# Rescheduling the FFN tail: split FFN products, earlier late layer norms, new PSUM placement and a batched final select

A Trainium2 kernel in Tile, reviewed for correctness before it was run.

## The reference

~~~python
import numpy as np
import jax
import jax.numpy as jnp
def _softmax(x, axis=-1):
    return jax.nn.softmax(x, axis=axis)
def _gelu(x):
    return jax.nn.gelu(x, approximate=True)
def _silu(x):
    return jax.nn.silu(x)
def _sigmoid(x):
    return jax.nn.sigmoid(x)
def _layernorm(x, axis=-1, eps=1e-05):
    m = jnp.mean(x, axis=axis, keepdims=True)
    v = jnp.var(x, axis=axis, keepdims=True)
    return (x - m) / jnp.sqrt(v + eps)
def _scatter_add(tgt, idx, src, axis=0):
    return tgt.at[idx].add(src)
def _segment_sum(src, seg, n):
    return jax.ops.segment_sum(src, seg, n)
kernel_name = 'mk_seq_preln_d1_jaxref_r8_61decb'
def setup_inputs(seed: int=0):
    np.random.seed(seed)
    _w = jnp.asarray
    def _L0_attn_setup():
        import jax, jax.numpy as jnp
        import numpy as np
        import math
        NH, NKV, D = (32, 8, 128)
        def _alibi_slopes(n):
            cp2 = 2 ** math.floor(math.log2(n))
            base = 2.0 ** (-8.0 / cp2)
            slopes = base ** np.arange(1, cp2 + 1, dtype=np.float32)
            if cp2 != n:
                extra_base = 2.0 ** (-4.0 / cp2)
                extra = extra_base ** np.arange(1, 1 + 2 * (n - cp2), 2, dtype=np.float32)
                slopes = np.concatenate([slopes, extra])
            return slopes.astype(np.float32)
        key = jax.random.key(seed)
        k1, k2, k3 = jax.random.split(key, 3)
        B, S, H = (4, 128, 512)
        qkv_out = NH * D + 2 * NKV * D
        return {'hidden_states': jax.random.normal(k1, (B, S, H), jnp.float32) * 0.02, 'w_qkv': jax.random.normal(k2, (H, qkv_out), jnp.float32) * 0.02, 'w_o': jax.random.normal(k3, (NH * D, H), jnp.float32) * 0.02}
    _L0_attn_in = _L0_attn_setup()
    def _L0_ffn_setup():
        import jax, jax.numpy as jnp
        import numpy as np
        IN_F = 512
        OUT_F = 512
        N_CLUSTERS = 64
        THRESHOLD = 0.01
        TEMPERATURE = 0.1
        BATCH, SEQ = (4, 256)
        key = jax.random.key(seed)
        k1, k2, k3, k4, k5 = jax.random.split(key, 5)
        s = 1.0 / np.sqrt(IN_F)
        return {'input': jax.random.normal(k1, (BATCH, SEQ, IN_F), dtype=jnp.float32), 'weight': jax.random.normal(k2, (OUT_F, IN_F), dtype=jnp.float32) * s, 'bias': jax.random.uniform(k3, (OUT_F,), dtype=jnp.float32, minval=-s, maxval=s), 'centroids': jax.random.normal(k4, (N_CLUSTERS, IN_F), dtype=jnp.float32) * s, 'assignments': jax.random.randint(k5, (OUT_F,), 0, N_CLUSTERS, dtype=jnp.int32)}
    _L0_ffn_in = _L0_ffn_setup()
    _d = {'L0_attn_hidden_states': _L0_attn_in['hidden_states'], 'L0_attn_w_qkv': _L0_attn_in['w_qkv'], 'L0_attn_w_o': _L0_attn_in['w_o'], 'L0_ffn_weight': _L0_ffn_in['weight'], 'L0_ffn_bias': _L0_ffn_in['bias'], 'L0_ffn_centroids': _L0_ffn_in['centroids'], 'L0_ffn_assignments': _L0_ffn_in['assignments']}
    _x0 = _d['L0_attn_hidden_states']
    _d['L0_attn_hidden_states'] = jax.random.normal(jax.random.fold_in(jax.random.key(seed), 1), (8, 256, 512), dtype=_x0.dtype)
    del _x0
    return _d
def reference(L0_attn_hidden_states, L0_attn_w_qkv, L0_attn_w_o, L0_ffn_weight, L0_ffn_bias, L0_ffn_centroids, L0_ffn_assignments):
    def _L0_attn_ref(hidden_states, w_qkv, w_o):
        import jax, jax.numpy as jnp
        import numpy as np
        import math
        NH, NKV, D = (32, 8, 128)
        def _alibi_slopes(n):
            cp2 = 2 ** math.floor(math.log2(n))
            base = 2.0 ** (-8.0 / cp2)
            slopes = base ** np.arange(1, cp2 + 1, dtype=np.float32)
            if cp2 != n:
                extra_base = 2.0 ** (-4.0 / cp2)
                extra = extra_base ** np.arange(1, 1 + 2 * (n - cp2), 2, dtype=np.float32)
                slopes = np.concatenate([slopes, extra])
            return slopes.astype(np.float32)
        B, S, H = hidden_states.shape
        G = NH // NKV
        scale = D ** (-0.5)
        qkv = hidden_states @ w_qkv
        q = qkv[..., :NH * D].reshape(B, S, NKV, G, D)
        k = qkv[..., NH * D:NH * D + NKV * D].reshape(B, S, NKV, D)
        v = qkv[..., NH * D + NKV * D:].reshape(B, S, NKV, D)
        scores = jnp.einsum('bqhgd,bkhd->bhgqk', q, k) * scale
        slopes = jnp.asarray(_alibi_slopes(NH)).reshape(NKV, G)
        pos = jnp.arange(S)
        rel = pos[:, None] - pos[None, :]
        sqrt_dist = jnp.sqrt(jnp.maximum(rel, 0).astype(jnp.float32))
        bias = -slopes[:, :, None, None] * sqrt_dist
        bias = jnp.where(rel[None, None] >= 0, bias, -jnp.inf)
        attn = jax.nn.softmax(scores + bias[None], axis=-1)
        out = jnp.einsum('bhgqk,bkhd->bqhgd', attn, v).reshape(B, S, NH * D)
        return out @ w_o
    def _L0_ffn_ref(input, weight, bias, centroids, assignments):
        import jax, jax.numpy as jnp
        import numpy as np
        IN_F = 512
        OUT_F = 512
        N_CLUSTERS = 64
        THRESHOLD = 0.01
        TEMPERATURE = 0.1
        BATCH, SEQ = (4, 256)
        shape = input.shape
        x = input.reshape(-1, shape[-1])
        dots = jax.nn.softmax(x @ centroids.T / TEMPERATURE, axis=-1)
        hits = dots > THRESHOLD
        query_sel = jnp.any(hits, axis=1)
        cluster_sel = jnp.any(hits, axis=0)
        row_sel = cluster_sel[assignments]
        dense = x @ weight.T + bias
        out = jnp.where(query_sel[:, None] & row_sel[None, :], dense, jnp.zeros((), dense.dtype))
        return out.reshape(*shape[:-1], -1)
    x = L0_attn_hidden_states
    x = x + _L0_attn_ref(_layernorm(x, axis=-1), L0_attn_w_qkv, L0_attn_w_o)
    x = x + _L0_ffn_ref(_layernorm(x, axis=-1), L0_ffn_weight, L0_ffn_bias, L0_ffn_centroids, L0_ffn_assignments)
    return x
_drawn_inputs = setup_inputs
def setup_inputs(seed=0):
    import zlib
    import numpy as np
    out = dict(_drawn_inputs(seed))
    spreads = {}
    factors = {'L0_ffn_bias': 3.354}
    for name, (base, spread) in spreads.items():
        noise = np.random.default_rng([zlib.crc32(name.encode()), seed]).standard_normal(out[name].shape)
        drawn = base * np.exp(spread * noise) if base else spread * noise
        out[name] = jnp.asarray(drawn.astype(out[name].dtype))
    for name, factor in factors.items():
        out[name] = (out[name] * factor).astype(out[name].dtype)
    return out
~~~

## The kernel before

This version passed the check below.

~~~python
import math
from contextlib import ExitStack
import numpy as np
import concourse.bass as bass
import concourse.bacc as bacc
import concourse.tile as tile
from concourse import mybir
from concourse.bass import ts
from concourse.bass_utils import run_bass_kernel_spmd
from concourse.masks import make_identity
from concourse._compat import with_exitstack
F32 = mybir.dt.float32
I32 = mybir.dt.int32
AF = mybir.ActivationFunctionType
ALU = mybir.AluOpType
AX = mybir.AxisListType
PSUM = bass.MemoryType.PSUM
B, S, H = 8, 256, 512
NH, NKV, D = 32, 8, 128
G = NH // NKV
NCL = 64
P = 128
NC_H = H // P
PT_TOK = 2 * S
NPAIR = B // 2
TPP = PT_TOK // P
NT = B * S // P
EPS = 1e-5
THRESHOLD = 0.01
TEMPERATURE = 0.1
MASKED = 3.0e38
X2_BUFS = 8
def alibi_slopes(n):
    base = 2.0 ** (-8.0 / n)
    return [float(s) for s in base ** np.arange(1, n + 1, dtype=np.float32)]
def sqrt_distances():
    k = np.arange(P)[:, None]
    q = np.arange(S)[None, :]
    d = np.where(q >= k, np.sqrt(np.maximum(q - k, 0).astype(np.float32)), np.float32(MASKED))
    return np.ascontiguousarray(d.astype(np.float32))
@with_exitstack
def block_kernel(
    ctx: ExitStack,
    tc: tile.TileContext,
    x: bass.AP,
    w_qkv: bass.AP,
    w_o: bass.AP,
    w_ffn_t: bass.AP,
    ffn_bias: bass.AP,
    centroids_t: bass.AP,
    assignments: bass.AP,
    dist: bass.AP,
    out: bass.AP,
):
    nc = tc.nc
    xf = x.flatten_outer_dims()
    of = out.flatten_outer_dims()
    slopes = alibi_slopes(NH)
    ctx.enter_context(tc.manual_schedule())
    const = ctx.enter_context(tc.tile_pool(name="const", bufs=1))
    wpool = ctx.enter_context(tc.tile_pool(name="w", bufs=1))
    work = ctx.enter_context(tc.tile_pool(name="work", bufs=1))
    small = ctx.enter_context(tc.tile_pool(name="small", bufs=4))
    dram = ctx.enter_context(tc.tile_pool(name="dram", bufs=4, space=bass.MemoryType.DRAM))
    p_acc = ctx.enter_context(tc.tile_pool(name="p_acc", bufs=3, space=PSUM))
    p_long = ctx.enter_context(tc.tile_pool(name="p_long", bufs=1, space=PSUM))
    p_sc = ctx.enter_context(tc.tile_pool(name="p_sc", bufs=2, space=PSUM))
    p_tp = ctx.enter_context(tc.tile_pool(name="p_tp", bufs=1, space=PSUM))
    x2_hbm = [dram.tile([PT_TOK, H], F32, tag=f"x2_hbm{p}", name=f"x2_hbm{p}", bufs=1) for p in range(NPAIR - 2)]
    y_hbm = [dram.tile([PT_TOK, H], F32, tag=f"y_hbm{p}", name=f"y_hbm{p}", bufs=1) for p in range(NPAIR - 2)]
    alibi_hbm = [dram.tile([P, G * S], F32, tag=f"al_hbm{kv}", name=f"al_hbm{kv}", bufs=1) for kv in range(NKV)]
    sub = ALU.subtract
    gp, ve = nc.gpsimd.tensor_tensor, nc.vector.tensor_tensor
    def a_side(raw, s1, s2, s4):
        return dict(A11=raw[0], A12=raw[1], A21=raw[2], A22=raw[3], S1=s1, S2=s2, S3=raw[2], S4=s4)
    def b_side(raw, t1, t2, t4):
        return dict(B11=raw[0], B12=raw[1], B21=raw[2], B22=raw[3], T1=t1, T2=t2, T3=raw[1], T4=t4)
    def a_sums(tt, a, which="S1 S2 S3 S4"):
        for s in which.split():
            if callable(a[s]):
                a[s] = a[s]()
            if s == "S1":
                tt(a["S1"], a["A21"], a["A22"], ALU.add)
            elif s == "S2":
                tt(a["S2"], a["S1"], a["A11"], sub)
            elif s == "S3":
                tt(a["S3"], a["A11"], a["A21"], sub)
            else:
                tt(a["S4"], a["A12"], a["S2"], sub)
    def b_sums(tt, b, which="T1 T2 T3 T4"):
        for s in which.split():
            if callable(b[s]):
                b[s] = b[s]()
            if s == "T1":
                tt(b["T1"], b["B12"], b["B11"], sub)
            elif s == "T2":
                tt(b["T2"], b["B22"], b["T1"], sub)
            elif s == "T3":
                tt(b["T3"], b["B22"], b["B12"], sub)
            else:
                tt(b["T4"], b["B21"], b["T2"], sub)
    FACTORS = {1: ("A11", "B11"), 2: ("A12", "B21"), 3: ("S4", "B22"), 4: ("A22", "T4"),
               5: ("S1", "T1"), 6: ("S2", "T2"), 7: ("S3", "T3")}
    def strassen(name, tag, a, b, pairs, c, n):
        ps = {}
        def product(i, bank, first):
            mms = pairs(a[FACTORS[i][0]], b[FACTORS[i][1]])
            for j, (cols, lhsT, rhs) in enumerate(mms):
                nc.tensor.matmul(bank[:, cols], lhsT=lhsT, rhs=rhs, start=first and j == 0,
                                 stop=j == len(mms) - 1, skip_group_check=True)
        def like(bank, x):
            return bank[:, :n] if len(x.shape) == 2 else bank[:, :n].rearrange("p (e t) -> p e t", e=x.shape[1])
        def step(i):
            if i in (1, 5):
                pool, t = (p_long, tag) if i == 1 else (p_acc, "acc")
                ps[i] = pool.tile([P, 512], F32, tag=t, name=f"ps_{name}{'ac'[i == 5]}")
            if i in (1, 6, 7, 4):
                product(i, ps[1], i == 1)
                x = c[{1: 0, 6: 1, 7: 3, 4: 2}[i]]
                nc.scalar.copy(x, like(ps[1], x))
            elif i == 2:
                bank = p_acc.tile([P, 512], F32, tag="acc", name=f"ps_{name}b")
                product(2, bank, True)
                nc.vector.tensor_add(c[0], c[0], like(bank, c[0]))
            elif i == 5:
                product(5, ps[5], True)
                nc.vector.tensor_add(c[3], c[3], like(ps[5], c[3]))
            else:
                product(3, ps[5], False)
                nc.vector.tensor_add(c[1], c[1], like(ps[5], c[1]))
        return step
    x2 = {}
    def load_x2(t):
        x2[t] = work.tile([P, H], F32, tag="x2", name=f"x2_{t}", bufs=X2_BUFS)
        nc.sync.dma_start(x2[t], xf[ts(t, P), :])
    xn_sb = {}
    wv, wk, wq, wo = {}, {}, {}, {}
    HH = H // 2
    def load_wv(p, half, behind=None):
        w = wpool.tile([P, NC_H, 512], F32, tag="wv", name="wv")
        if behind is not None:
            nc.gpsimd.tensor_copy(w[:, 0, :1], behind[:, 0, :1])
        nc.sync.dma_start(
            w, w_qkv[:, (NH + NKV) * D + half * 512 : (NH + NKV) * D + (half + 1) * 512]
            .rearrange("(c p) n -> p c n", p=P))
        wv[p, half] = [w[:, 2 * k : 2 * k + 2, ts(m, HH)] for m in range(2) for k in range(2)]
    def load_w_ffn():
        w = wpool.tile([P, NC_H, H + NCL], F32, tag="wv", name="w_ffn")
        nc.sync.dma_start(w[:, :, :H], w_ffn_t.rearrange("(c p) n -> p c n", p=P))
        nc.sync.dma_start(w[:, :, H:], centroids_t.rearrange("(c p) n -> p c n", p=P))
        return w
    def load_wk(p, j):
        w = wpool.tile([P, NC_H, 2 * D], F32, tag="wk", name="wk")
        nc.sync.dma_start(
            w, w_qkv[:, (NH + 2 * j) * D : (NH + 2 * j + 2) * D].rearrange("(c p) n -> p c n", p=P))
        wk[p, j] = [w[:, 2 * k : 2 * k + 2, ts(m, D)] for m in range(2) for k in range(2)]
    def sum_weights(tt, blocks, at, n, which="S1 S2 S3 S4"):
        s = wpool.tile([P, 3, 2, n], F32, tag="e_t", name="e_t")
        blocks[at] = a_side(blocks[at], *(s[:, j] for j in range(3)))
        a_sums(tt, blocks[at], which)
    def load_wq(g):
        kv = g % NKV
        w = wpool.tile([P, NC_H, G * D], F32, tag="wq", name="wq", bufs=2)
        nc.sync.dma_start(
            w, w_qkv[:, kv * G * D : (kv + 1) * G * D].rearrange("(c p) n -> p c n", p=P))
        v = w.rearrange("p (k c) (e m d) -> p k c e m d", k=2, e=2, m=2)
        s = [lambda n=n, b=b: wpool.tile([P, 2, 2, D], F32, tag=f"wq_{n}", name=f"wq_{n}", bufs=b)
             for n, b in (("s1", 2), ("s2", 1), ("s4", 1))]
        wq[g] = a_side([v[:, k, :, :, m, :] for m in range(2) for k in range(2)], *s)
    def load_wo(g):
        kv = g % NKV
        w = wpool.tile([P, 2, 2, 2, HH], F32, tag="wo", name="wo", bufs=2)
        nc.sync.dma_start(
            w.rearrange("p e k n c -> p (e k) (n c)"),
            w_o[kv * G * D : (kv + 1) * G * D, :].rearrange("(h p) n -> p h n", p=P))
        t = [lambda n=n, b=b: wpool.tile([P, 2, HH], F32, tag=f"wo_{n}", name=f"wo_{n}", bufs=b)
             for n, b in (("t1", 2), ("t2", 1), ("t4", 1))]
        wo[g] = b_side([w[:, :, k, n, :] for k in range(2) for n in range(2)], *t)
    for i in range(TPP):
        load_x2(i)
    load_wk(0, 0)
    load_wq(0)
    eps = const.tile([P, 1], F32, name="eps")
    nc.gpsimd.memset(eps, EPS)
    ones = const.tile([P, P], F32, name="ones")
    nc.gpsimd.memset(ones, 1.0)
    ident = const.tile([P, P], F32, name="ident")
    make_identity(nc, ident)
    dist_sb = const.tile([P, S], F32, name="dist_sb")
    nc.gpsimd.dma_start(dist_sb, dist)
    hits_any = const.tile([P, NCL], F32, name="hits_any")
    nc.vector.memset(hits_any, 0.0)
    bias_bc = const.tile([P, H], F32, name="bias_bc")
    def norm_stats(*tiles):
        n = len(tiles)
        mv = small.tile([P, 2, 2], F32, tag="mv", name="mv", bufs=2)[:, :n]
        for j, t in enumerate(tiles):
            stats = small.tile([P, 6], F32, tag="stats", name=f"stats_{t}")
            nc.vector.bn_stats(stats, x2[t])
            nc.vector.bn_aggr(mv[:, j], stats)
        return mv, tiles
    def norm_root(found):
        mv, tiles = found
        rstd = small.tile([P, 2], F32, tag="rstd", name="rstd", bufs=2)[:, : len(tiles)]
        nc.scalar.activation(rstd, mv[:, :, 1], AF.Sqrt, bias=eps)
        return mv, tiles, rstd
    def norm_scale(found):
        mv, tiles, rstd = found
        nc.vector.reciprocal(rstd, rstd)
        shift = small.tile([P, 2], F32, tag="shift", name="shift", bufs=2)[:, : len(tiles)]
        nc.vector.scalar_tensor_tensor(shift, mv[:, :, 0], -1.0, rstd, ALU.mult, ALU.mult)
        return tiles, rstd, shift
    def norm_write(found, tags=("xn", "xn")):
        tiles, rstd, shift = found
        for j, t in enumerate(tiles):
            xn = xn_sb[t] = work.tile([P, H], F32, tag=tags[j], name=f"xn_{t}", bufs=2)
            nc.scalar.activation(xn, x2[t], AF.Identity, bias=shift[:, j : j + 1], scale=rstd[:, j : j + 1])
    def normalise(found, tags=("xn", "xn")):
        norm_write(norm_scale(norm_root(found)), tags)
    def transpose_into(dst, xn, t, tp=None, copy=nc.scalar.copy):
        if tp is None:
            tp = p_tp.tile([P, 512], F32, tag="tp", name=f"tpx_{t}")
        for c in range(NC_H):
            nc.tensor.transpose(tp[:, ts(c, P)], xn[:, ts(c, P)], ident)
        copy(dst, tp.rearrange("p (c q) -> p c q", c=NC_H))
    xT = {}
    xB = {}
    def norm_tile(p, i, **kw):
        if i == 0:
            xT[p] = work.tile([P, NC_H, PT_TOK], F32, tag="xT", name="xT", bufs=2)
        t = p * TPP + i
        transpose_into(xT[p][:, :, ts(i, P)], xn_sb[t], t, **kw)
    def sum_x(p, which):
        if p in xB:
            b_sums(ve, xB[p], which)
            return
        s = work.tile([P, 3, 2, S], F32, tag="xT_t", name="xT_t")
        xB[p] = b_side([xT[p][:, 2 * k : 2 * k + 2, ts(n, S)] for k in range(2) for n in range(2)],
                       *(s[:, j] for j in range(3)))
        b_sums(ve, xB[p], which)
    kT_sb, qT_sb, v_sb = {}, {}, {}
    def project_v(p, half, i):
        if i == 0:
            v_sb[p, half] = work.tile([P, TPP, 512], F32, tag="v", name="v", bufs=2)
        v = v_sb[p, half]
        return strassen("v", "aw", wv[p, half], xB[p],
                        lambda w, x: [(slice(0, HH), x[:, c, ts(i, P)], w[:, c, :]) for c in range(2)],
                        [v[:, n * 2 + i, ts(m, HH)] for m in range(2) for n in range(2)], HH)
    def project_k(p, j):
        kT = kT_sb[p, j] = work.tile([P, 2, PT_TOK], F32, tag="kT", name="kT", bufs=2)
        return strassen("k", "aw", wk[p, j], xB[p],
                        lambda w, x: [(slice(0, S), w[:, c, :], x[:, c, :]) for c in range(2)],
                        [kT[:, m, ts(n, S)] for m in range(2) for n in range(2)], S)
    def project_q(g):
        qT = qT_sb[g] = work.tile([P, G, PT_TOK], F32, tag="qT", name="qT", bufs=2)
        v = qT.rearrange("p (e m) t -> p e m t", m=2)
        return strassen("q", "aq", wq[g], xB[g // NKV],
                        lambda w, x: [(ts(e, S), w[:, c, e, :], x[:, c, :]) for e in range(2) for c in range(2)],
                        [v[:, :, m, ts(n, S)] for m in range(2) for n in range(2)], 512)
    bias_sb = {}
    def alibi_bias(g):
        p, kv = divmod(g, NKV)
        t = bias_sb[g] = work.tile([P, G, S], F32, tag="alibi", name="alibi", bufs=2)
        if p == 0:
            for h in range(G):
                nc.gpsimd.tensor_scalar(t[:, h, :], dist_sb, -slopes[kv * G + h], None, ALU.mult)
            nc.sync.dma_start(alibi_hbm[kv], t.rearrange("p h q -> p (h q)"))
        else:
            nc.sync.dma_start(t.rearrange("p h q -> p (h q)"), alibi_hbm[kv])
    K0, K1 = G * S, G * P
    J0, J1 = K0 // 32, K1 // 32
    s_sb, inv_sb, bc_sb = {}, {}, {}
    def scores(u, i):
        g, bb = divmod(u, 2)
        qT, kT = qT_sb[g], kT_sb[g // NKV, g % NKV // 2][:, g % 2, :]
        t0 = bb * S
        bias = bias_sb[g]
        if i == 0:
            s_sb[u] = work.tile([P, K0 + K1], F32, tag="s", name="s", bufs=3)
        s = s_sb[u]
        sc = p_sc.tile([P, 512], F32, tag="sc", name="sc")
        if i < 2:
            hh = 2 * i
            nc.tensor.matmul(sc, lhsT=kT[:, t0 : t0 + P], rhs=qT[:, hh : hh + 2, t0 : t0 + S],
                             start=True, stop=True)
            nc.vector.scalar_tensor_tensor(
                s[:, hh * S : (hh + 2) * S], sc, D ** -0.5,
                bias[:, hh : hh + 2, :].rearrange("p h q -> p (h q)"), ALU.mult, ALU.add)
        else:
            nc.tensor.matmul(sc, lhsT=kT[:, t0 + P : t0 + S], rhs=qT[:, :, t0 + P : t0 + S],
                             start=True, stop=True)
            nc.vector.scalar_tensor_tensor(
                s[:, K0:].rearrange("p (h q) -> p h q", h=G), sc.rearrange("p (h q) -> p h q", h=G),
                D ** -0.5, bias[:, :, :P], ALU.mult, ALU.add)
    def over_keys(s, r, which, op):
        a, b = which * J0, 2 * J0 + which * J1
        first, second = r[:, a : a + J0], r[:, b : b + J1]
        nc.vector.tensor_reduce(first, s[:, :K0].rearrange("p (j q) -> p j q", q=32), AX.X, op, apply_transpose=True)
        nc.vector.tensor_reduce(second, s[:, K0:].rearrange("p (j q) -> p j q", q=32), AX.X, op, apply_transpose=True)
        late = first.rearrange("p (h i) -> p h i", h=G)[:, :, 4:8]
        nc.vector.tensor_tensor(late, late, second.rearrange("p (h i) -> p h i", h=G), op)
    def over_quadrants(u, r, has_max, has_sum):
        lo, hi = (0 if has_max else J0), (2 * J0 if has_sum else J0)
        tp = p_tp.tile([P, 512], F32, tag="tp", name="tp_r")
        nc.tensor.transpose(tp[:hi, :P], r[:, :hi], ident)
        row = small.tile([2 * J0, 32], F32, tag="row", name="row", bufs=2)
        for on, a, op in ((has_max, 0, ALU.max), (has_sum, J0, ALU.add)):
            if on:
                nc.vector.tensor_reduce(row[a : a + J0], tp[a : a + J0, :P].rearrange("j (c q) -> j q c", q=32),
                                        AX.X, op)
        if has_sum:
            nc.vector.reciprocal(row[J0:], row[J0:])
        hbm = dram.tile([2 * J0, 32], F32, tag="row_hbm", name="row_hbm")
        nc.sync.dma_start(hbm[lo:hi], row[lo:hi])
        for on, i in ((has_max, 0), (has_sum, 1)):
            if on:
                if i == 0 or u == 0:
                    bc_sb[u] = work.tile([P, 2, G, S], F32, tag="bc", name="bc")
                to = bc_sb[min(u, NU - 1)][:, i if u < NU else 0]
                if i == 1:
                    inv_sb[u - 1] = to
                nc.sync.dma_start(to.rearrange("p h q -> p (h q)"),
                                  hbm[ts(i, J0)].rearrange("j q -> (j q)").partition_broadcast(P))
    def subtract_max(u, i):
        s, mx = s_sb[u], bc_sb[u][:, 0]
        if i == 0:
            k0 = s[:, :K0].rearrange("p (h q) -> p h q", h=G)
            gp(k0, k0, mx, sub)
        else:
            k1 = s[:, K0:].rearrange("p (h q) -> p h q", h=G)
            ve(k1, k1, mx[:, :, P:], sub)
    o_sb = {}
    def attend(u, e):
        g, bb = divmod(u, 2)
        p, kv = divmod(g, NKV)
        v = v_sb[p, kv // 4]
        vc = ts(kv % 4, D)
        i0 = bb * 2
        pT, inv = s_sb[u], inv_sb[u]
        if e == 0:
            oT = work.tile([P, 2, 2, 2, P], F32, tag="oT", name="oT")
            o_s = work.tile([P, 3, 2, P], F32, tag="o_s", name="o_s")
            o_sb[u] = oT, a_side([oT[:, :, k, m, :] for m in range(2) for k in range(2)],
                                 *(o_s[:, j] for j in range(3)))
        oT = o_sb[u][0]
        hh = 2 * e
        av = p_acc.tile([P, 512], F32, tag="acc", name="av")
        av3 = av.rearrange("p (h q) -> p h q", h=2)
        nc.tensor.matmul(av, lhsT=v[:, i0, vc], rhs=pT[:, hh * S : (hh + 2) * S], start=True, stop=False)
        nc.tensor.matmul(av3[:, :, P:S], lhsT=v[:, i0 + 1, vc],
                         rhs=pT[:, K0 + hh * P : K0 + (hh + 2) * P].rearrange("p (h q) -> p h q", h=2),
                         start=False, stop=True)
        ve(oT[:, e].rearrange("p k m q -> p k (m q)"), av3, inv[:, hh : hh + 2, :], ALU.mult)
    late_adds = []
    def project_out(u):
        direct = u == NU - 1
        g, bb = divmod(u, 2)
        a, b = o_sb[u][1], wo[g]
        t = g // NKV * TPP + bb * 2
        c11, c12, c21, c22 = (x2[t + m][:, ts(n, HH)] for m in range(2) for n in range(2))
        snap = None if direct else work.tile([P, 3, HH], F32, tag="snap", name="snap")
        ps = {}
        def product(i, bank, first):
            x, y = a[FACTORS[i][0]], b[FACTORS[i][1]]
            for e in range(2):
                nc.tensor.matmul(bank[:, :HH], lhsT=x[:, e, :], rhs=y[:, e, :], start=first and e == 0,
                                 stop=e == 1, skip_group_check=True)
        def step(i):
            if i in (1, 6, 7, 4):
                if i == 1:
                    ps[1] = p_long.tile([P, 512], F32, tag="aw", name="ps_oa")
                product(i, ps[1], i == 1)
                if i == 4:
                    nc.vector.tensor_add(c21, c21, ps[1][:, :HH])
                else:
                    j, c = {1: (0, c11), 6: (1, c12), 7: (2, c22)}[i]
                    if direct:
                        nc.vector.tensor_add(c, c, ps[1][:, :HH])
                        return
                    nc.scalar.copy(snap[:, j], ps[1][:, :HH])
                    late_adds.append((c, snap[:, j]))
            elif i == 2:
                bank = p_acc.tile([P, 512], F32, tag="acc", name="ps_ob")
                product(2, bank, True)
                nc.vector.tensor_add(c11, c11, bank[:, :HH])
            else:
                if i == 5:
                    ps[5] = p_acc.tile([P, 512], F32, tag="acc", name="ps_oc")
                product(i, ps[5], i == 5)
                c = c22 if i == 5 else c12
                nc.vector.tensor_add(c, c, ps[5][:, :HH])
        return step
    def flush_adds():
        for c, s in late_adds:
            gp(c, c, s, ALU.add)
        late_adds.clear()
    y_sb, xnT_sb, stores = {}, {}, []
    def ffn_transpose(t, tag="xnT", **kw):
        xnT_sb[t] = work.tile([P, NC_H, P], F32, tag=tag, name=f"xnT_{tag}")
        transpose_into(xnT_sb[t], xn_sb[t], t, **kw)
    ffn_sb = {}
    SPLIT = (1, 2, 3)
    def ffn_product(t, w, at, n, bank, chunks=range(NC_H)):
        for c in chunks:
            nc.tensor.matmul(bank[:, :n], lhsT=xnT_sb[t][:, c, :], rhs=w[:, c, at : at + n],
                             start=c == 0, stop=c == NC_H - 1)
    def ffn_logits_product(t, w_ffn):
        lg = p_sc.tile([P, 512], F32, tag="sc", name="lg")
        ffn_product(t, w_ffn, H, NCL, lg)
        ffn_sb[t] = lg[:, :NCL]
    def ffn_dense(t, w_ffn, chunks=range(NC_H)):
        if 0 in chunks:
            y_sb[t] = [p_acc.tile([P, 512], F32, tag="acc", name="ps_f")]
        ffn_product(t, w_ffn, 0, H, y_sb[t][0], chunks)
    def ffn_both(t, w_ffn):
        second = p_sc.tile([P, 512], F32, tag="sc", name="ps_lg")
        ffn_product(t, w_ffn, HH, HH + NCL, second)
        first = p_acc.tile([P, 512], F32, tag="acc", name="ps_f")
        ffn_product(t, w_ffn, 0, HH, first)
        ffn_sb[t] = second[:, HH : HH + NCL]
        y_sb[t] = [first[:, :HH], second[:, :HH]]
    def ffn_max(t):
        lg = ffn_sb[t]
        nmax = small.tile([P, 1], F32, tag="cmax", name="cmax")
        nc.vector.tensor_reduce(nmax, lg, AX.X, ALU.max, negate=True)
        nc.vector.tensor_scalar(nmax, nmax, 1.0 / TEMPERATURE, None, ALU.mult)
        ffn_sb[t] = lg, nmax
    def ffn_exp(t, e=None):
        lg, nmax = ffn_sb[t]
        if e is None:
            e = small.tile([P, NCL], F32, tag="e", name="e", bufs=3)
        esum = small.tile([P, 1], F32, tag="esum", name="esum")
        nc.scalar.activation(e, lg, AF.Exp, bias=nmax, scale=1.0 / TEMPERATURE, accum_out=esum)
        ffn_sb[t] = e, esum
    def ffn_bias_add(t, y=None):
        if y is None:
            y = work.tile([P, H], F32, tag="y", name="y", bufs=2)
        n = H // len(y_sb[t])
        for h, ps in enumerate(y_sb[t]):
            nc.vector.tensor_add(y[:, ts(h, n)], ps, bias_bc[:, ts(h, n)])
        y_sb[t] = y
    def ffn_hits(t):
        e, esum = ffn_sb[t]
        nc.vector.reciprocal(esum, esum)
        nc.vector.tensor_scalar(e, e, esum, THRESHOLD, ALU.mult, ALU.is_gt)
        nc.vector.tensor_tensor(hits_any, hits_any, e, ALU.max)
    def ffn_qsel(t):
        qsel = small.tile([P, 1], F32, tag="qsel", name="qsel")
        nc.vector.tensor_reduce(qsel, ffn_sb[t][0], AX.X, ALU.max)
        ffn_sb[t] = qsel
    def ffn_end(t):
        p, i = divmod(t, TPP)
        y, qsel = y_sb[t], ffn_sb[t]
        if t in SPLIT:
            nc.vector.tensor_scalar(y, y, qsel, None, ALU.mult)
        else:
            nc.vector.scalar_tensor_tensor(y, y, qsel, x2[t], ALU.mult, ALU.add)
        if p < NPAIR - 2:
            stores.append((y_hbm[p][ts(i, P), :], y))
            stores.append((x2_hbm[p][ts(i, P), :], x2[t]))
    NG = NPAIR * NKV
    NU = 2 * NG
    SPP = 2 * NKV
    onehot = const.tile([NCL, H], F32, name="onehot")
    def load_assignments():
        asg = work.tile([NCL, H], I32, tag="y", name="asg", bufs=2)
        nc.sync.dma_start(asg, assignments.partition_broadcast(NCL))
        return asg
    def onehot_of_columns(asg):
        wrap = work.tile([NCL, H], F32, tag="y", name="wrap", bufs=2)
        nc.vector.tensor_copy(onehot, asg)
        nc.vector.tensor_scalar(wrap, onehot, 0.0, float(NCL), ALU.is_lt, ALU.mult)
        nc.vector.tensor_add(onehot, onehot, wrap)
        nc.vector.tensor_scalar(onehot, onehot, 0.0, float(NCL - 1), ALU.max, ALU.min)
        cid_i = const.tile([NCL, 1], I32, name="cid_i")
        nc.gpsimd.iota(cid_i, pattern=[[0, 1]], base=0, channel_multiplier=1)
        cid = const.tile([NCL, 1], F32, name="cid")
        nc.vector.tensor_copy(cid, cid_i)
        nc.vector.tensor_scalar(onehot, onehot, cid, None, ALU.is_equal)
    warm = small.tile([P, 1], F32, tag="qsel", name="warm")
    nc.scalar.activation(warm, eps, AF.Sqrt)
    tp1 = p_sc.tile([P, 512], F32, tag="sc", name="tpx_1")
    tp2 = p_sc.tile([P, 512], F32, tag="sc", name="tpx_2")
    for i in range(14):
        nc.tensor.matmul(tp1[:, :P], lhsT=ones, rhs=ones, start=True, stop=True)
    found01 = norm_stats(0, 1)
    normalise(found01)
    found23 = norm_stats(2, 3)
    norm_tile(0, 0)
    sum_x(0, "")
    found23 = norm_root(found23)
    norm_tile(0, 1, tp=tp1, copy=nc.vector.tensor_copy)
    norm_write(norm_scale(found23), tags=("y", "y"))
    alibi_bias(0)
    sum_weights(gp, wk, (0, 0), D, "S1")
    load_wv(0, 0, wk[0, 0]["S1"])
    a_sums(gp, wk[0, 0], "S2 S3 S4")
    a_sums(gp, wq[0], "S1 S2")
    load_wq(1)
    load_wo(0)
    nc.sync.dma_start(bias_bc, ffn_bias.partition_broadcast(P))
    k, q = project_k(0, 0), project_q(0)
    k(1)
    norm_tile(0, 2, tp=tp2, copy=nc.vector.tensor_copy)
    norm_tile(0, 3)
    k(2)
    sum_x(0, "T1 T2 T3 T4")
    a_sums(gp, wq[0], "S3 S4")
    q(1), q(2), k(6), k(7), k(5), k(4), k(3)
    sum_weights(ve, wv, (0, 0), HH)
    q(6), q(7), q(5), q(4), q(3)
    a_sums(gp, wq[1], "S1 S2 S3")
    w_ffn = None
    y_late = None
    back = []
    last = NT - TPP
    first_late = last - TPP
    found = None
    for u in range(NU + 2):
        g, bb = divmod(u, 2)
        p, kv = divmod(g, NKV)
        slot = u % SPP
        own, old, out_ = u < NU, 0 < u <= NU, u >= 2
        more_q, more_p = own and g + 1 < NG, own and p + 1 < NPAIR
        r = small.tile([P, 2 * (J0 + J1)], F32, tag="r", name="r", bufs=2) if own or old else None
        nothing = lambda i: None
        if own:
            scores(u, 0)
            scores(u, 1)
        flush_adds()
        if bb == 0 and g >= 1:
            b_sums(gp, wo[g - 1], "T2 T4")
        if 0 < u < NU:
            subtract_max(u - 1, 0)
        e, qq = nothing, nothing
        if own and slot in (0, 1, 8, 9):
            e = project_v(p, slot // 8, bb)
        elif own and slot in (3, 7, 11):
            e = project_k(p, (slot + 1) // 4)
        elif more_p and slot == 15:
            e = project_k(p + 1, 0)
        if more_q:
            if bb == 0:
                q = project_q(g + 1)
            qq = q
        ww = {}
        def w(*steps):
            for i in steps:
                if out_:
                    if i == 1:
                        ww[0] = project_out(u - 2)
                    ww[0](i)
        t_ffn = None
        if own and 3 <= slot < 7 and 0 < p < NPAIR - 1:
            t_ffn = (p - 1) * TPP + slot - 3
        if u >= NU - 2:
            t_ffn = first_late + u - (NU - 2)
        def f(part):
            if t_ffn is not None:
                if part == 0:
                    ffn_transpose(t_ffn)
                elif part == 1:
                    ffn_both(t_ffn, w_ffn)
                    ffn_max(t_ffn)
                    ffn_exp(t_ffn)
                elif part == 2:
                    ffn_bias_add(t_ffn, y_late[:, t_ffn % TPP, :] if t_ffn >= first_late else None)
                else:
                    ffn_hits(t_ffn)
                    ffn_qsel(t_ffn)
                    ffn_end(t_ffn)
        t_norm = None
        if more_p and slot in (10, 11):
            t_norm = (p + 1) * TPP + 2 * (slot - 10)
        elif own and p > 0 and slot in (2, 4) and p < NPAIR - 1:
            t_norm = (p - 1) * TPP + slot - 2
        elif u in (NU - 3, NU - 1):
            t_norm = (NPAIR - 2) * TPP + u - (NU - 3)
        def norm(part):
            nonlocal found
            if t_norm is not None:
                found = (lambda _: norm_stats(t_norm, t_norm + 1), norm_root, norm_scale, norm_write)[part](found)
        def max_and_old():
            scores(u, 2)
            over_keys(s_sb[u], r, 0, ALU.max)
            if old:
                subtract_max(u - 1, 1)
            if u > 0 and slot in (0, 8):
                a_sums(ve, wv[p, slot // 8], "S3 S4")
        def more_sums():
            if more_p and slot == 14:
                sum_x(p + 1, "T3 T4")
        def exp_old():
            if old:
                nc.scalar.activation(s_sb[u - 1], s_sb[u - 1], AF.Exp)
        def sum_old():
            if old:
                over_keys(s_sb[u - 1], r, 1, ALU.add)
        alone = u == 0 or NU - 2 <= u < NU
        def rows_max():
            if alone:
                over_quadrants(u, r, True, False)
        def rows():
            if old:
                over_quadrants(u, r, own and not alone, True)
        def behind_rows():
            f(3)
            norm(2)
            if own and (slot == 7 or slot == 15 and more_p):
                sum_weights(ve, wv, (p, 1) if slot == 7 else (p + 1, 0), HH, "S1 S2")
            if more_p and slot == 13:
                sum_x(p + 1, "T1 T2")
        def av(i):
            if out_:
                attend(u - 2, i)
                if i == 1:
                    a_sums(gp, o_sb[u - 2][1])
        def x(i):
            if more_p and slot in (11, 12):
                norm_tile(p + 1, 2 * (slot - 11) + i)
        if bb == 0 and own:
            qq(1), e(1), max_and_old(), e(2), f(0), av(0), e(6), exp_old(), av(1), more_sums(), rows_max(), f(1), e(7), qq(2)
            if u == 4:
                onehot_of_columns(asg)
            f(2), norm(0), e(5), e(4), qq(6), e(3), x(0), w(1), x(1), sum_old(), w(5, 6), norm(1), qq(7), w(2)
            rows(), behind_rows(), w(7, 3), norm(3), w(4)
        elif u < NU - 1:
            e(1), qq(4), e(2), max_and_old(), f(0), e(6), av(0), exp_old(), e(7), av(1), f(1), e(5), qq(5)
            f(2), norm(0), e(4), e(3), x(0), w(1), x(1), sum_old(), w(5, 6), norm(1), qq(3), w(2)
            rows(), behind_rows(), w(7, 3), norm(3), w(4)
        elif own:
            max_and_old(), f(0), av(0), exp_old(), av(1), rows_max(), f(1)
            f(2), norm(0), w(1), sum_old(), w(5, 6), norm(1), w(2)
            rows(), subtract_max(u, 0), subtract_max(u, 1)
            f(3), norm(2), w(7)
            nc.scalar.activation(s_sb[u], s_sb[u], AF.Exp)
            w(3), norm(3), w(4)
        elif bb == 0:
            sum_old(), av(0), av(1), f(0), rows(), f(1), w(1, 5), f(2), w(6, 2, 7, 3, 4), f(3)
        else:
            av(0), f(0), av(1), f(1)
            normalise(norm_stats(last, last + 1), tags=("y", "y"))
            ffn_hits(t_ffn), ffn_qsel(t_ffn)
            w(1), f(2), w(2, 5, 6)
            ffn_transpose(last)
            w(3)
            found = norm_root(norm_stats(last + 2))
            ffn_transpose(last + 1, "snap")
            w(7)
            norm_write(norm_scale(found))
            ffn_logits_product(last, w_ffn), ffn_logits_product(last + 1, w_ffn)
            w(4)
        for dst, src in stores:
            nc.sync.dma_start(dst, src)
        stores.clear()
        if bb == 0:
            if own and g + 2 < NG:
                load_wq(g + 2)
            if more_q:
                alibi_bias(g + 1)
                a_sums(gp, wq[g + 1], "S4")
            if slot in (2, 6, 10) and own or more_p and slot == 14:
                sum_weights(gp, wk, (p + (slot == 14), (slot + 2) // 4 % 4), D)
        else:
            if own and g + 2 < NG:
                a_sums(gp, wq[g + 2], "S1 S2 S3")
            if own:
                b_sums(gp, wo[g], "T1 T3")
            if more_q:
                load_wo(g + 1)
        if own and slot in (0, 4, 8):
            load_wk(p, slot // 4 + 1)
        if more_p and slot == 12:
            load_wk(p + 1, 0)
        if own and slot == 1 and 0 < p < NPAIR - 1 or u == NU - 6:
            w_ffn = load_w_ffn()
        if own and slot == (6 if 0 < p < NPAIR - 1 else 4):
            load_wv(p, 1)
        if more_p and slot == 10:
            load_wv(p + 1, 0)
        if more_p and slot == 8:
            for i in range(TPP):
                load_x2((p + 1) * TPP + i)
        if u == 2:
            asg = load_assignments()
        if u == NU - 3:
            y_late = work.tile([P, TPP, H], F32, tag="v", name="y_late", bufs=2)
        if u == NU - 1:
            for i, (tag, pool) in enumerate((("xT", work), ("wq", wpool))):
                both = []
                for hbm in (x2_hbm[i], y_hbm[i]):
                    t = pool.tile([P, TPP, H], F32, tag=tag, name=f"back_{tag}", bufs=2)
                    nc.sync.dma_start(t, hbm.rearrange("(i p) h -> p i h", p=P))
                    both.append(t)
                back.append(both)
            y_last = [work.tile([P, 2, H], F32, tag=tag, name=f"y_{tag}", bufs=2) for tag in ("kT", "alibi")]
    y_of = lambda i: y_last[i // 2][:, i % 2, :]
    ffn_dense(last, w_ffn)
    normalise(norm_stats(last + 3))
    ffn_max(last), ffn_exp(last)
    ffn_max(last + 1), ffn_exp(last + 1)
    ffn_transpose(last + 2, copy=nc.vector.tensor_copy)
    ffn_transpose(last + 3, "o_s", tp=p_acc.tile([P, 512], F32, tag="acc", name="tpx_late"), copy=nc.vector.tensor_copy)
    ffn_logits_product(last + 2, w_ffn), ffn_logits_product(last + 3, w_ffn)
    ffn_max(last + 2), ffn_exp(last + 2)
    ffn_max(last + 3), ffn_exp(last + 3, work.tile([P, NCL], F32, tag="kT", name="e_last", bufs=2))
    ffn_dense(last + 1, w_ffn, (0, 1))
    for i in range(4):
        ffn_hits(last + i)
    cnt = p_tp.tile([P, 512], F32, tag="tp", name="cnt")
    nc.tensor.matmul(cnt[:NCL, :P], lhsT=hits_any, rhs=ones, start=True, stop=True)
    csel = work.tile([NCL, P], F32, tag="oT", name="csel")
    nc.vector.tensor_scalar(csel, cnt[:NCL, :P], 0.0, None, ALU.is_gt)
    rsel = p_tp.tile([P, 512], F32, tag="tp", name="rsel")
    nc.tensor.matmul(rsel, lhsT=csel, rhs=onehot, start=True, stop=True)
    ffn_dense(last + 1, w_ffn, (2, 3))
    for i in (2, 3, 0):
        ffn_qsel(last + i)
    for i in (2, 3):
        nc.scalar.activation(y_of(i), bias_bc, AF.Copy, scale=ffn_sb[last + i])
        gp(y_of(i), y_of(i), x2[last + i], ALU.add)
    ffn_end(last - 1), ffn_bias_add(last, y_of(0)), ffn_end(last), ffn_qsel(last + 1)
    ffn_dense(last + 2, w_ffn)
    rsel_sb = work.tile([P, H], F32, tag="s", name="rsel_sb", bufs=3)
    nc.scalar.copy(rsel_sb, rsel)
    ffn_dense(last + 3, w_ffn)
    ffn_bias_add(last + 1, y_of(1)), ffn_end(last + 1)
    for t in SPLIT:
        xt, yt = back[0][0][:, t, :], back[0][1][:, t, :]
        gp(yt, yt, rsel_sb, ALU.mult)
        gp(xt, xt, yt, ALU.add)
        nc.gpsimd.dma_start(of[ts(t, P), :], xt)
    n = 0
    for t in range(NT):
        if t in SPLIT:
            continue
        p, i = divmod(t, TPP)
        if t >= last + 2:
            nc.vector.scalar_tensor_tensor(y_of(i), y_sb[t][0], ffn_sb[t], y_of(i), ALU.mult, ALU.add)
        if p < NPAIR - 2:
            xt, yt = back[p][0][:, i, :], back[p][1][:, i, :]
        else:
            xt, yt = x2[t], y_of(i) if t >= last else y_sb[t]
        nc.vector.copy_predicated(xt, rsel.bitcast(I32), yt)
        (nc.sync if n % 2 == 0 else nc.scalar).dma_start(of[ts(t, P), :], xt)
        n += 1
def kernel(**inputs):
    arrays = {
        "x": np.ascontiguousarray(inputs["L0_attn_hidden_states"]),
        "w_qkv": np.ascontiguousarray(inputs["L0_attn_w_qkv"]),
        "w_o": np.ascontiguousarray(inputs["L0_attn_w_o"]),
        "w_ffn_t": np.ascontiguousarray(np.asarray(inputs["L0_ffn_weight"]).T),
        "ffn_bias": np.ascontiguousarray(inputs["L0_ffn_bias"]),
        "centroids_t": np.ascontiguousarray(np.asarray(inputs["L0_ffn_centroids"]).T),
        "assignments": np.ascontiguousarray(inputs["L0_ffn_assignments"]),
        "dist": sqrt_distances(),
    }
    nc = bacc.Bacc("TRN2", target_bir_lowering=False, num_devices=1)
    args = [
        nc.dram_tensor(f"in_{name}", a.shape, mybir.dt.from_np(a.dtype), kind="ExternalInput").ap()
        for name, a in arrays.items()
    ]
    args.append(nc.dram_tensor("out_0", (B, S, H), F32, kind="ExternalOutput").ap())
    with tile.TileContext(nc) as tc:
        block_kernel(tc, *args)
    r = run_bass_kernel_spmd(nc, [{f"in_{name}": a for name, a in arrays.items()}], core_ids=[0])
    return r.results[0]["out_0"]
~~~

## The change

The change shortens the last steps of the fused attention and FFN block. It splits the two-bank FFN product into separately placed halves, so that PE work can sit between row reductions. It moves the layer-norm statistics of tiles 10 to 13 earlier and spreads the last four tiles' logits and dense products over the idle `p_long` banks. The reload of the spilled tiles moves to `u == NU`, and pair 1 is finished with one broadcast `copy_predicated` and one large store.

~~~diff
--- before.py
+++ after.py
@@ -403,23 +403,25 @@
     def ffn_product(t, w, at, n, bank, chunks=range(NC_H)):
         for c in chunks:
             nc.tensor.matmul(bank[:, :n], lhsT=xnT_sb[t][:, c, :], rhs=w[:, c, at : at + n],
                              start=c == 0, stop=c == NC_H - 1)
-    def ffn_logits_product(t, w_ffn):
-        lg = p_sc.tile([P, 512], F32, tag="sc", name="lg")
+    def ffn_logits_product(t, w_ffn, pool=p_sc, tag="sc"):
+        lg = pool.tile([P, 512], F32, tag=tag, name="lg")
         ffn_product(t, w_ffn, H, NCL, lg)
         ffn_sb[t] = lg[:, :NCL]
-    def ffn_dense(t, w_ffn, chunks=range(NC_H)):
+    def ffn_dense(t, w_ffn, chunks=range(NC_H), pool=p_acc, tag="acc"):
         if 0 in chunks:
-            y_sb[t] = [p_acc.tile([P, 512], F32, tag="acc", name="ps_f")]
+            y_sb[t] = [pool.tile([P, 512], F32, tag=tag, name="ps_f")]
         ffn_product(t, w_ffn, 0, H, y_sb[t][0], chunks)
-    def ffn_both(t, w_ffn):
+    def ffn_second(t, w_ffn):
         second = p_sc.tile([P, 512], F32, tag="sc", name="ps_lg")
         ffn_product(t, w_ffn, HH, HH + NCL, second)
+        ffn_sb[t] = second[:, HH : HH + NCL]
+        y_sb[t] = [None, second[:, :HH]]
+    def ffn_first(t, w_ffn):
         first = p_acc.tile([P, 512], F32, tag="acc", name="ps_f")
         ffn_product(t, w_ffn, 0, HH, first)
-        ffn_sb[t] = second[:, HH : HH + NCL]
-        y_sb[t] = [first[:, :HH], second[:, :HH]]
+        y_sb[t][0] = first[:, :HH]
     def ffn_max(t):
         lg = ffn_sb[t]
         nmax = small.tile([P, 1], F32, tag="cmax", name="cmax")
         nc.vector.tensor_reduce(nmax, lg, AX.X, ALU.max, negate=True)
@@ -559,9 +561,11 @@
             if t_ffn is not None:
                 if part == 0:
                     ffn_transpose(t_ffn)
                 elif part == 1:
-                    ffn_both(t_ffn, w_ffn)
+                    ffn_second(t_ffn, w_ffn)
+                elif part == 1.5:
+                    ffn_first(t_ffn, w_ffn)
                     ffn_max(t_ffn)
                     ffn_exp(t_ffn)
                 elif part == 2:
                     ffn_bias_add(t_ffn, y_late[:, t_ffn % TPP, :] if t_ffn >= first_late else None)
@@ -575,8 +579,10 @@
         elif own and p > 0 and slot in (2, 4) and p < NPAIR - 1:
             t_norm = (p - 1) * TPP + slot - 2
         elif u in (NU - 3, NU - 1):
             t_norm = (NPAIR - 2) * TPP + u - (NU - 3)
+            if u == NU - 3:
+                found_late = norm_stats(t_norm + 2, t_norm + 3)
         def norm(part):
             nonlocal found
             if t_norm is not None:
                 found = (lambda _: norm_stats(t_norm, t_norm + 1), norm_root, norm_scale, norm_write)[part](found)
@@ -618,39 +624,47 @@
         def x(i):
             if more_p and slot in (11, 12):
                 norm_tile(p + 1, 2 * (slot - 11) + i)
         if bb == 0 and own:
-            qq(1), e(1), max_and_old(), e(2), f(0), av(0), e(6), exp_old(), av(1), more_sums(), rows_max(), f(1), e(7), qq(2)
+            qq(1), e(1), max_and_old(), e(2), f(0), av(0), e(6), exp_old(), av(1), more_sums(), f(1), rows_max(), f(1.5), e(7), qq(2)
             if u == 4:
                 onehot_of_columns(asg)
             f(2), norm(0), e(5), e(4), qq(6), e(3), x(0), w(1), x(1), sum_old(), w(5, 6), norm(1), qq(7), w(2)
             rows(), behind_rows(), w(7, 3), norm(3), w(4)
         elif u < NU - 1:
-            e(1), qq(4), e(2), max_and_old(), f(0), e(6), av(0), exp_old(), e(7), av(1), f(1), e(5), qq(5)
+            e(1), qq(4), e(2), max_and_old(), f(0), e(6), av(0), exp_old(), e(7), av(1), f(1), f(1.5), e(5), qq(5)
             f(2), norm(0), e(4), e(3), x(0), w(1), x(1), sum_old(), w(5, 6), norm(1), qq(3), w(2)
-            rows(), behind_rows(), w(7, 3), norm(3), w(4)
+            rows(), behind_rows()
+            if u == NU - 3:
+                found_late = norm_scale(norm_root(found_late))
+            w(7, 3), norm(3), w(4)
         elif own:
-            max_and_old(), f(0), av(0), exp_old(), av(1), rows_max(), f(1)
-            f(2), norm(0), w(1), sum_old(), w(5, 6), norm(1), w(2)
+            max_and_old(), f(0), av(0), exp_old(), av(1), rows_max(), f(1), f(1.5)
+            f(2), w(1), sum_old(), w(5, 6), w(2)
             rows(), subtract_max(u, 0), subtract_max(u, 1)
-            f(3), norm(2), w(7)
+            w(7)
+            norm_write(found_late)
             nc.scalar.activation(s_sb[u], s_sb[u], AF.Exp)
-            w(3), norm(3), w(4)
+            w(3), w(4)
+            t_old = t_ffn
         elif bb == 0:
-            sum_old(), av(0), av(1), f(0), rows(), f(1), w(1, 5), f(2), w(6, 2, 7, 3, 4), f(3)
+            sum_old(), av(0), av(1), f(0), f(1), rows()
+            ffn_hits(t_old), ffn_qsel(t_old), ffn_end(t_old)
+            f(1.5), w(1, 5), f(2), w(6, 2, 7)
+            flush_adds()
+            w(3, 4), f(3)
+            found = norm_root(norm_stats(last, last + 1))
         else:
-            av(0), f(0), av(1), f(1)
-            normalise(norm_stats(last, last + 1), tags=("y", "y"))
-            ffn_hits(t_ffn), ffn_qsel(t_ffn)
-            w(1), f(2), w(2, 5, 6)
-            ffn_transpose(last)
-            w(3)
+            av(0), f(0), norm_write(norm_scale(found), tags=("y", "y")), av(1), f(1)
+            ffn_max(t_ffn), ffn_exp(t_ffn)
+            w(1, 2, 5, 6, 3)
             found = norm_root(norm_stats(last + 2))
-            ffn_transpose(last + 1, "snap")
             w(7)
+            ffn_transpose(last), ffn_transpose(last + 1, "snap")
             norm_write(norm_scale(found))
-            ffn_logits_product(last, w_ffn), ffn_logits_product(last + 1, w_ffn)
             w(4)
+            normalise(norm_stats(last + 3))
+            ffn_first(t_ffn, w_ffn), f(2), f(3)
         for dst, src in stores:
             nc.sync.dma_start(dst, src)
         stores.clear()
         if bb == 0:
@@ -684,9 +698,9 @@
         if u == 2:
             asg = load_assignments()
         if u == NU - 3:
             y_late = work.tile([P, TPP, H], F32, tag="v", name="y_late", bufs=2)
-        if u == NU - 1:
+        if u == NU:
             for i, (tag, pool) in enumerate((("xT", work), ("wq", wpool))):
                 both = []
                 for hbm in (x2_hbm[i], y_hbm[i]):
                     t = pool.tile([P, TPP, H], F32, tag=tag, name=f"back_{tag}", bufs=2)
@@ -694,57 +708,60 @@
                     both.append(t)
                 back.append(both)
             y_last = [work.tile([P, 2, H], F32, tag=tag, name=f"y_{tag}", bufs=2) for tag in ("kT", "alibi")]
     y_of = lambda i: y_last[i // 2][:, i % 2, :]
-    ffn_dense(last, w_ffn)
-    normalise(norm_stats(last + 3))
+    ffn_logits_product(last, w_ffn, p_long, "aq")
+    ffn_transpose(last + 2, copy=nc.vector.tensor_copy)
+    ffn_logits_product(last + 1, w_ffn)
     ffn_max(last), ffn_exp(last)
+    ffn_transpose(last + 3, "o_s", tp=p_acc.tile([P, 512], F32, tag="acc", name="tpx_late"), copy=nc.vector.tensor_copy)
     ffn_max(last + 1), ffn_exp(last + 1)
-    ffn_transpose(last + 2, copy=nc.vector.tensor_copy)
-    ffn_transpose(last + 3, "o_s", tp=p_acc.tile([P, 512], F32, tag="acc", name="tpx_late"), copy=nc.vector.tensor_copy)
     ffn_logits_product(last + 2, w_ffn), ffn_logits_product(last + 3, w_ffn)
     ffn_max(last + 2), ffn_exp(last + 2)
+    ffn_hits(last)
     ffn_max(last + 3), ffn_exp(last + 3, work.tile([P, NCL], F32, tag="kT", name="e_last", bufs=2))
-    ffn_dense(last + 1, w_ffn, (0, 1))
-    for i in range(4):
+    ffn_dense(last, w_ffn, (0, 1))
+    for i in (1, 2, 3):
         ffn_hits(last + i)
     cnt = p_tp.tile([P, 512], F32, tag="tp", name="cnt")
     nc.tensor.matmul(cnt[:NCL, :P], lhsT=hits_any, rhs=ones, start=True, stop=True)
     csel = work.tile([NCL, P], F32, tag="oT", name="csel")
     nc.vector.tensor_scalar(csel, cnt[:NCL, :P], 0.0, None, ALU.is_gt)
+    ffn_dense(last + 1, w_ffn, (0,))
     rsel = p_tp.tile([P, 512], F32, tag="tp", name="rsel")
     nc.tensor.matmul(rsel, lhsT=csel, rhs=onehot, start=True, stop=True)
-    ffn_dense(last + 1, w_ffn, (2, 3))
+    ffn_dense(last, w_ffn, (2, 3))
     for i in (2, 3, 0):
         ffn_qsel(last + i)
     for i in (2, 3):
         nc.scalar.activation(y_of(i), bias_bc, AF.Copy, scale=ffn_sb[last + i])
         gp(y_of(i), y_of(i), x2[last + i], ALU.add)
-    ffn_end(last - 1), ffn_bias_add(last, y_of(0)), ffn_end(last), ffn_qsel(last + 1)
-    ffn_dense(last + 2, w_ffn)
+    ffn_qsel(last + 1)
+    ffn_dense(last + 1, w_ffn, (1, 2, 3))
     rsel_sb = work.tile([P, H], F32, tag="s", name="rsel_sb", bufs=3)
     nc.scalar.copy(rsel_sb, rsel)
+    ffn_dense(last + 2, w_ffn, pool=p_long, tag="aw")
     ffn_dense(last + 3, w_ffn)
-    ffn_bias_add(last + 1, y_of(1)), ffn_end(last + 1)
     for t in SPLIT:
         xt, yt = back[0][0][:, t, :], back[0][1][:, t, :]
         gp(yt, yt, rsel_sb, ALU.mult)
         gp(xt, xt, yt, ALU.add)
         nc.gpsimd.dma_start(of[ts(t, P), :], xt)
-    n = 0
-    for t in range(NT):
-        if t in SPLIT:
-            continue
+    xt, yt = back[1]
+    nc.vector.copy_predicated(xt, rsel.bitcast(I32).unsqueeze(1).to_broadcast([P, TPP, H]), yt)
+    nc.scalar.dma_start(of[PT_TOK : 2 * PT_TOK, :].rearrange("(i p) h -> p i h", p=P), xt)
+    for n, t in enumerate((8, 9, 10, last, 11, last + 1, 0, last + 2, last + 3)):
         p, i = divmod(t, TPP)
+        if t in (last, last + 1):
+            ffn_bias_add(t, y_of(i)), ffn_end(t)
         if t >= last + 2:
             nc.vector.scalar_tensor_tensor(y_of(i), y_sb[t][0], ffn_sb[t], y_of(i), ALU.mult, ALU.add)
         if p < NPAIR - 2:
             xt, yt = back[p][0][:, i, :], back[p][1][:, i, :]
         else:
             xt, yt = x2[t], y_of(i) if t >= last else y_sb[t]
         nc.vector.copy_predicated(xt, rsel.bitcast(I32), yt)
         (nc.sync if n % 2 == 0 else nc.scalar).dma_start(of[ts(t, P), :], xt)
-        n += 1
 def kernel(**inputs):
     arrays = {
         "x": np.ascontiguousarray(inputs["L0_attn_hidden_states"]),
         "w_qkv": np.ascontiguousarray(inputs["L0_attn_w_qkv"]),
~~~

## The check

The check is the build for the chip, then a run in the instruction-level simulator with its race detector on. The run must end, and the outputs must be finite and agree with the reference within bounds. The ways it can end:

A. it passes
B. a data race: two accesses to the same memory (SBUF, PSUM or DRAM) that nothing orders, a PSUM bank conflict among them
C. a semaphore race: a wait that different increments can meet, or an increment or clear that is not ordered with a wait and can change what the wait sees
D. deadlock or hang: instructions wait on each other for ever, whether the build finds the cycle, the simulator stops, or the run times out
E. NaN or inf turns up in an output or on the way
F. wrong values: finite, but they differ from the reference by more than the check allows
G. a read of memory that was never written or still holds another tile's data, or an access out of bounds
H. the build refuses the kernel: no space, an operand or instruction that the hardware rules do not allow, or a check of the builder such as low-precision accumulation
I. the chip stops the program with an error

## The review, before the run

Constants: NU = 64, `last` = 12, `first_late` = 8. The kernel runs under `tc.manual_schedule()`, so each engine is taken to follow the written order. A slot request is therefore safe when it comes after the last written use of the tile it replaces. The existing code keeps to this everywhere checked (`bc`, `oT`, `wq_s2`, `wo_t2`).

**Least trusted: tag `xnT`.** `ffn_transpose` allocates `work.tile([P, NC_H, P], F32, tag=tag, ...)` with no `bufs`. The pool is `tile_pool(name="work", bufs=1)`, so the tag has one slot. The old `ffn_both` finished every read of a tile before the next transpose. The split no longer does.

At u = 65, `t_ffn` = 11:
- `f(0)` writes xnT for tile 11, and `f(1)` reads it in `ffn_second`.
- `ffn_transpose(last), ffn_transpose(last + 1, "snap")` follows. Tile 12 requests the only `xnT` slot.
- `ffn_first(t_ffn, w_ffn)` comes after `w(4)` and `normalise(norm_stats(last + 3))`. It still reads `xnT_sb[11]` in four matmuls.

The ScalarE copy that first writes tile 12's xnT waits for the release of tile 11's, so it waits for those four matmuls. On PE they stand behind the transposes of tile 13. Those need the single `tp` bank (`p_tp`, bufs=1), which is held until that same ScalarE copy has run. PE waits on ScalarE and ScalarE waits on PE. The Trainium skill's TensorE page says that only weight loads are pulled ahead and matmuls stay in order, so the hardware queue cannot break the cycle.

The tail repeats the pattern. `ffn_transpose(last + 2, copy=nc.vector.tensor_copy)` asks for the slot of tile 12. `ffn_dense(last, w_ffn, (0, 1))` and `(2, 3)` read `xnT_sb[12]` later, behind `ffn_logits_product(last + 2, ...)`, which needs the new tile. Two slots would satisfy both places; one satisfies neither. Only a scheduler free to hoist the matmuls would escape.

**Checked and found safe**
- `found_late`: tiles 10 and 11 are complete after the flush at u = 50, before the statistics at u = 61. `mv`, `rstd` and `shift` have two slots, and no other norm but that of tiles 8 and 9 in the same trip allocates before u = 64.
- `xn` (bufs=2): tiles 8 and 9 are transposed at u = 62 and at the start of u = 63, before `norm_write(found_late)`.
- Statistics of tiles 12 and 13 at u = 64: `flush_adds()` after `w(6, 2, 7)`, then `w(3, 4)`, completes all four quadrants first.
- Tile 14: steps 1, 2, 5, 6, 3 complete `c11` and `c12` before its statistics. The accumulating order 1, 6, 7, 4 in `ps[1]` is kept.
- `rows_max()` after `f(1)`: it still follows `av(1)`, so the single `bc` slot is free.
- `acc` (3 banks): `tpx_late` is evacuated before the dense products; tiles 12, 13 and 15 then fill three banks.
- `p_long`: `aq` is idle after the last `project_q`, and `aw` after `project_out(63)`.
- `sc` (2 banks): the second half for tile 11 is released by `f(2)`, and `lg` of tile 13 is read before `lg` of tile 15 is written.
- `t_old` = 9: `f(2)` fills `y_late[:, 1]` at u = 63, and hits, qsel and end run at u = 64. `e` has three slots.
- Reload at u = 64: both `xT` and both `wq` slots have had their last readers.
- Coverage: nine listed tiles, four of pair 1 and three in `SPLIT` make 16. The store to `of[PT_TOK : 2 * PT_TOK]` uses the same `(i p)` order as the load.
- Numerics: the products and signs are unchanged. The broadcast mask gives every tile the same row selection.

The broadcast of a PSUM mask by `unsqueeze(1).to_broadcast` is new and carries a small build risk.

Chances: A 7%, B 1%, C 1%, D 80%, E 1%, F 2%, G 4%, H 4%, I 0%.
Forecast: D.

## The result

The version deadlocked.

~~~text
DeadlockException: Deadlock detected!
Tile tpx_13_8510 (needed by I-8511, InstMatmult from kernel.py::224) is waiting for a slot of tag 'tp' of pool 'p_tp' (bufs=1); all of that tag's slots are held by tpx_12_8503.
Tile xnT_xnT_8502 (needed by I-8508, InstTensorCopy from kernel.py::225) is waiting for a slot of tag 'xnT' of pool 'work' (bufs=1); all of that tag's slots are held by xnT_xnT_8442.
If the tiles on a line above must be live at the same time, raise bufs= for their tag or give some of them another tag.
  line 781, in kernel: with tile.TileContext(nc) as tc:
~~~

## The repair

A later version passed the same check. Against the failing version:

~~~diff
--- before.py
+++ after.py
@@ -659,7 +659,7 @@
             w(1, 2, 5, 6, 3)
             found = norm_root(norm_stats(last + 2))
             w(7)
-            ffn_transpose(last), ffn_transpose(last + 1, "snap")
+            ffn_transpose(last, "bc"), ffn_transpose(last + 1, "snap")
             norm_write(norm_scale(found))
             w(4)
             normalise(norm_stats(last + 3))
~~~

## Why

**The fault.** `ffn_transpose` takes its destination from `work` with `tag=tag` and no `bufs`. The pool is `tile_pool(name="work", bufs=1)`, so tag `xnT` has one slot. The change split `ffn_both` into `ffn_second` and `ffn_first`, and in the last trip it put another transpose into `xnT` between the halves.

In the last trip u = 65, since the loop runs to `NU + 2` and NU is 64. There `t_ffn = first_late + u - (NU - 2)` is 8 + 3 = 11, and `last` is 12. The relevant code order is:

1. `f(0)` writes the `xnT` tile of token tile 11. `f(1)` reads it in `ffn_second`.
2. `ffn_transpose(last)` transposes tile 12 into the only `tp` bank. Its copy is the first write of a new `xnT` tile.
3. `ffn_transpose(last + 1, "snap")` transposes tile 13, and it also needs the `tp` bank.
4. After `w(4)` and `normalise(norm_stats(last + 3))`, `ffn_first(t_ffn, w_ffn)` reads tile 11's `xnT` in four more matmuls.

**How the message follows.** Two edges of the cycle are printed.

- The copy I-8508 needs `xnT_xnT_8502`, and the slot is held by `xnT_xnT_8442`. By code order the holder is tile 11's tile: tile 10's readers all end in the trip before. The waiter comes first and the holder's last readers come later, in step 4.
- The matmul I-8511 needs `tpx_13_8510`, and the bank is held by `tpx_12_8503`. That bank is freed by tile 12's copy, which is I-8508.

The third edge is not printed. On PE the matmuls of `ffn_first` are written after tile 13's transposes, so, with PE kept in written order, they cannot be issued while I-8511 waits. So the copy waits for `ffn_first`, `ffn_first` stands behind tile 13's transposes, and those wait for the copy.

The earlier version had no cycle at this place because `ffn_both` finished all its reads of tile 11 in `f(1)`, ahead of `ffn_transpose(last)`.

**The repair.** Its one changed line is `ffn_transpose(last, "bc"), ffn_transpose(last + 1, "snap")`. Only the tag of tile 12 differs; the `"snap"` call is the same as before.

Tile 12 now asks for the `bc` slot. That slot's last holder is `bc_sb[63]`. Its final readers are the two `attend(63, ...)` multiplies run by `av(0)` and `av(1)` in the same trip, both written before the transposes. So the slot becomes free without anything later. The copy runs, the `tp` bank is released, tile 13 is transposed, and `ffn_first` follows. A `bc` tile holds 2 × 4 × 256 floats per partition and the new one 4 × 128, so it fits.

This cures the fault. Tiles 11 and 12 really are live together, and they now have separate storage. No check is loosened.

**The tail.** The failing version had a second place of the same kind. `ffn_transpose(last + 2, copy=nc.vector.tensor_copy)` asks for `xnT`, while `ffn_dense(last, w_ffn, (0, 1))` and `(2, 3)` still have to read tile 12. They stand behind `ffn_logits_product(last + 2, w_ffn)`, which needs the new tile. By code order this would also close a cycle, but the message does not show it and it was not run alone. The repair removes it too: tile 12 is in `bc`, which nothing later requests, and tile 14 needs only tile 11's slot.

**Not settled.** The message itself suggests raising `bufs=`. Two slots for `xnT` would satisfy both places by code order, but that was not run, and whether SBUF has room for it is not shown. Moving `ffn_first` ahead of the transposes, also not run, would leave the tail's cycle.

## On a chip

The build raises the exception, so no program reaches a chip. If the same order and waits were issued, PE and ScalarE would wait on each other for ever: the Trainium skill's page on debugging hangs lists unsatisfiable waits as a cause of kernel hangs, and its TensorE page says matmuls start and finish in program order. That outcome is inferred and not run.

## The review in hindsight

The review named the cause and chose the right letter. The deciding step was to read the missing `bufs` in `ffn_transpose` together with the pool's `bufs=1`, and then to list the last-trip uses of `xnT` in code order: `f(0)`, `f(1)`, the transposes of tiles 12 and 13, then `ffn_first`. It did not stop at the slot conflict. It closed the loop through the single `tp` bank ("held until that same ScalarE copy has run"), and the tool's two lines are exactly those two holders.

It rested on one stated assumption, that `tc.manual_schedule()` keeps PE in written order. The build's deadlock fits that. Its remark that "Two slots would satisfy both places" agrees with the code order but was not run. The tail cycle that it added was not exercised either, though the repair covers it. No real flaw shows.

## What to carry to other kernels

When a helper that read a buffer in one go is split into parts, look at everything placed between the parts and ask whether any of it requests a slot of the same tag. A tag without its own `bufs` takes the pool's, so with `bufs=1` the first write of the next tile waits for every reader of the old one, those written later included. To see whether such a conflict is a deadlock, follow the remaining readers on their engine back to whatever they stand behind. A tag whose last readers are already written is a candidate to hold the extra tile, as `bc` was here; check that those readers wait on nothing later, that no later code requests the tag while the extra tile is live, and that the tile fits.
